# A change to a kernel

A Trainium2 kernel in raw Bass. Each change is traced through the code before it is run; then its result is given, and at the end why.

## The inputs

From the reference program:

~~~python
kernel_name = 'mk_conv_preact_d4_conv_nchw64_2818c5'
~~~

The reference program's inputs, by name, type and shape:

~~~text
x: float32 [8, 64, 96, 96]
L0_conv_W_qkv: float32 [384, 64]
L0_conv_W_out: float32 [64, 128]
L0_conv_b_out: float32 [64]
L0_conv_gamma: float32 [64]
L0_conv_beta: float32 [64]
L1_conv_W_off: float32 [128, 64, 3, 3]
L1_conv_W_conv: float32 [64, 64, 3, 3]
L1_conv_b_conv: float32 [64]
L2_conv_weight: float32 [64, 64, 3, 3]
L2_conv_bias: float32 [64]
L3_conv_weight: float32 [64, 64, 3, 3]
L3_conv_bias: float32 [64]
L3_conv_cm_weight: float32 [27, 72, 3, 3]
L3_conv_cm_bias: float32 [27]
~~~

## The kernel

This version passes the check below. Parts that the changes do not touch are left out, as marked.

~~~python
from contextlib import ExitStack
import concourse.bass as bass
from concourse import mybir
ALU = mybir.AluOpType
ACT = mybir.ActivationFunctionType
AX = mybir.AxisListType
F32 = mybir.dt.float32
I32 = mybir.dt.int32
C = 64
HW = 96
TOK = HW * HW
PAD1 = HW + 2
PAD2 = HW + 4
CHUNK = 1024
NCHUNK = TOK // CHUNK
TILES = TOK // 128
ROWS = 4
RT = HW // ROWS
PAIRS = RT // 2
RN = ROWS * HW
KK = 9
R = 2
DROWS = 8
DN = DROWS * HW
STEP_W = HW + 2 * R - 1
GROUPS = TILES // 2
STEPS = 4
GN = 256
NG = 2
META = 4 * (KK + 4 * KK)
TAB_W = HW + 3
TAB_H = HW + 2
TAB = TAB_H * TAB_W
DIRECTIONS = ((0, 1), (1, -1), (1, 0), (1, 1))
PLANE = 20 * 512
CUT = 80
PIECES = PAD2 * PAD2 // CUT
PARTS = 4
CREDIT = 8
EPS = 1e-5
G_NORM = NCHUNK
G_TAPS = (G_NORM + 1, G_NORM + 1 + 6)
G_CONV = (G_TAPS[1] + 6, G_TAPS[1] + 10)
G_COSINES = G_CONV[1] + 4
G_OFFSETS = G_COSINES + 2
assert G_OFFSETS + PARTS == GROUPS
PLACES = {0: ((), (), (), (), (), ()),
          1: (((0, 0),), (), ((0, 1),), ((0, 2),), ((0, 3),), ((0, None),))}
PART_ORDER = (2, 1, 3, 0)
CONV_PLACES = ((0,), (1, 2), (3, None))
SUM_PLACES = ((0,), (), (), (1,), (), (), (2,), (), (3,), (), (), (None,))
COSINE_PLACES = ((), (0,), (), (), (1,), (), (), (2,), (), (3,), (), (None,))
OFFSET_PLACES = ((0, 1), (2,), (3,))
FAR_BITS = 0x40000000
assert R == 2
class Chain:
    def __init__(self, engine, sem):
        self.engine, self.sem, self.count, self.before = engine, sem, 0, None
    def after(self):
        if self.before is not None:
            self.engine.wait_ge(*self.before)
            self.before = None
        return self.engine
    def own(self, instruction):
        instruction.then_inc(self.sem, 1)
        self.count += 1
        self.before = (self.sem, self.count)
        return self.before
    def named(self, instruction, sem, value):
        instruction.then_inc(sem, 1)
        self.before = (sem, value)
        return self.before
    def at(self, earlier):
        self.engine.wait_ge(*earlier)
        return self.engine
    def restart(self):
        if self.before is not None:
            self.after()
            self.engine.sem_inc(self.sem, 1)
        if self.count:
            self.engine.sem_clear(self.sem)
        self.count = 0
def build(nc, x, Wqkv, Wout, b_out, gamma, beta, Woff, Wconv, b_conv, W2, b2, W3, b3, Wcm, bcm, out):
    NB = x.shape[0]
    NP = NB // 2
    xin = x.rearrange("b c h w -> (b c) (h w)")
    xout = out.rearrange("b c h w -> (b c) (h w)")
    with ExitStack() as ctx:
        def sb(name, shape, dt=F32):
            return ctx.enter_context(nc.sbuf_tensor(name, shape, dt))
        def dram(name, shape):
            return nc.dram_tensor(name, shape, F32, kind="Internal").ap()
        def sem(name):
            s = ctx.enter_context(nc.semaphore(name))
            sems.append(s)
            return s
# ... lines 97 to 105 left out
        T = sb("work", [128, 12 * DN + (DROWS + 2 * R) * STEP_W])
# ... lines 107 to 117 left out
        w2 = sb("w2", [96, 128])
# ... lines 119 to 137 left out
        zero = sb("zero", [128, 512])
        taps = sb("taps", [128, 2 * R + 2])
# ... lines 140 to 142 left out
        metas = sb("metas", [128, 2, META])
        G = sb("gathered_corners", [128, NG, KK, 4 * C])
        V = sb("sampled", [128, 2, KK * C])
        W = sb("weighted_corners", [128, 4, KK * C])
        VT = sb("sampled_by_channel", [128, 2, 5, GN])
        res = sb("res", [128, GN])
        ob = sb("ob", [128, GN])
        ps = ctx.enter_context(nc.psum_tensor("ps", [128, 8, 512], F32))
        setup_dma, setup_pool, setup_v, setup_pe, setup_a = map(sem, ("setup_dma", "setup_pool", "setup_v", "setup_pe", "setup_a"))
        dve_own, act_own = sem("dve_own"), sem("act_own")
# ... lines 153 to 156 left out
        m_mm, m_cp, t1_mm, t1_cp, at_mm, at_cp, y_mm, y_cp = map(sem, (
            "m_mm", "m_cp", "t1_mm", "t1_cp", "at_mm", "at_cp", "y_mm", "y_cp"))
        y_scaled, x1_ready, x1_stored, xn1_ready = map(sem, ("y_scaled", "x1_ready", "x1_stored", "xn1_ready"))
        off_mm, off_read, clipped, parts_x, hats_y, hat_used, u_max, max_tr, deformed = map(sem, (
            "off_mm", "off_read", "clipped", "parts_x", "hats_y", "hat_used", "u_max", "max_tr", "deformed"))
        x1_back, conv_mm, conv_added = map(sem, ("x1_back", "conv_mm", "conv_added"))
        xn2_ready, c2_sum, c2_copied, c2_mm, c2_added = map(sem, ("xn2_ready", "c2_sum", "c2_copied", "c2_mm", "c2_added"))
        x3_stored, xn3_ready = sem("x3_stored"), sem("xn3_ready")
        n_copied, n_squared, n_tr, tab_cp, borders, cst_zeroed = map(sem, (
# ... lines 166 to 174 left out
        meta_loaded = (sem("meta_loaded0"), sem("meta_loaded1"))
        gathered = [sem(f"gathered{i}") for i in range(NG)]
        gather_may_start = sem("gather_may_start")
        weighted, transposed, vt_copied, proj_done, group_added, res_loaded, out_stored = map(sem, (
            "weighted", "transposed", "vt_copied", "proj_done", "group_added", "res_loaded", "out_stored"))
        x_flat1, x_flat2 = R1[:, 0:TOK], R2[:, 0:TOK]
        pad2_1 = R1[:, :].rearrange("p (h w) -> p h w", w=PAD2)
# ... lines 182 to 184 left out
        eq = T[:, 3 * CHUNK:5 * CHUNK]
        eqT = T[:, 5 * CHUNK:7 * CHUNK]
        u_, v_ = T[:, 0:DN], T[:, DN:2 * DN]
        cx = T[:, 2 * DN:6 * DN].rearrange("p (b n) -> p b n", b=4)
        hy = T[:, 6 * DN:8 * DN].rearrange("p (b n) -> p b n", b=2)
        inner, prod, prod2, prod3 = (T[:, q * DN:(q + 1) * DN] for q in range(8, 12))
        steps_x = T[:, 12 * DN:].rearrange("p (h w) -> p h w", w=STEP_W)
        omT = T[:, 0:TILES * 54].rearrange("p (t j) -> p t j", j=54)
        cst_n, cst_0 = (2 * ROWS + 2) * PAD2, TILES * 54
# ... lines 194 to 200 left out
        M = TILES // PARTS * 2 * KK
        coordinate_slots = [R1[:, q * M:(q + 1) * M] for q in range(7)]
        meta_all = R1[:, 7 * M:7 * M + GROUPS * META]
        norm2 = T[0:PIECES, 8000 + 8 * CUT:8000 + 18 * CUT]
        def rows(v):
            return v.rearrange("p (h w) -> p h w", w=HW)
        def setup():
# ... lines 208 to 249 left out
            with nc.Block() as block:
                @block.sync
                def _(sp):
                    for dst, src in loads:
                        sp.dma_start(dst, src).then_inc(setup_dma, 16)
                    sp.wait_ge(setup_v, 1)
                    for dst, src in stores:
                        sp.dma_start(dst, src).then_inc(setup_a, 16)
                    sp.wait_ge(setup_a, 16 * len(stores))
                @block.gpsimd
                def _(pool):
                    chain = Chain(pool, setup_pool)
                    def band(m, size, value, width=128):
                        chain.own(chain.after().memset(m, value))
                        v = m.rearrange("p (g d) -> p g d", d=size)
                        chain.own(chain.after().affine_select(out=v, in_=v, pattern=[[-size, width // size], [0, size]],
                                                              compare_op=ALU.is_ge, fill=0.0, base=0, channel_multiplier=1))
                        chain.own(chain.after().affine_select(out=v, in_=v, pattern=[[size, width // size], [0, size]],
                                                              compare_op=ALU.is_ge, fill=0.0, base=size - 1, channel_multiplier=-1))
# ... lines 269 to 283 left out
                POOL_OPS = 4 * 3 + 6
# ... lines 285 to 380 left out
                def _(sp):
                    for s in sems:
                        sp.sem_clear(s)
        def cosine_weights():
            pieces = []
            for dx in range(3):
                for i in range(2):
                    for dy in range(3):
                        pieces.append((wcs[dx * 8 + i * 4:dx * 8 + i * 4 + 4, dy, 27 * i:27 * i + 27],
                                       Wcm[:, C + 4:C + 8, dy, dx].rearrange("o c -> c o")))
                        for k in range(4):
                            r = 24 + k * 6 + dx * 2 + i
                            pieces.append((wcs[r:r + 1, dy, 27 * i:27 * i + 27],
                                           Wcm[:, C + 3 - k:C + 4 - k, dy, dx].rearrange("o c -> c o")))
            return pieces
        def program(block, p, prepare, sample):
# ... lines 397 to 415 left out
            def conv_rhs(view, border, r, dy, dx, count=ROWS):
                return view[:, bass.ds(r + (border + dy), count), border + dx:border + dx + HW]
            @block.sync
            def _(sp):
                def load_meta(g, slot):
                    sp.dma_start(metas[:, slot, :], meta_before[:, bass.ds(g * META, META)]).then_inc(meta_loaded[slot], 16)
                def load_res(g):
                    sp.dma_start(res[:, :], x3_before[:, bass.ds(g * GN, GN)]).then_inc(res_loaded, 16)
                def store_out(g):
                    sp.wait_ge(group_added, g + 2)
                    sp.dma_start(out_before[:, bass.ds(g * GN, GN)], ob[:, :]).then_inc(out_stored, 16)
                def group(g, e, last=False):
                    load_res(g)
                    if not last:
                        sp.wait_ge(weighted, g * STEPS + CREDIT)
                        load_meta(g + 1, 1 - e)
                    store_out(g)
# ... lines 433 to 450 left out
                def put_tile(t, e):
                    sp.wait_ge(cos_cp, t + 3)
                    for i in range(3):
                        planes = dotd[4 * i:4 * i + 4] if i < 2 else dotd[8:10]
                        of = cs[e][i:128:32] if i < 2 else cs[e][2:4]
                        sp.dma_start(planes[:, bass.ds(t * ROWS + 2, ROWS), 2:2 + HW], rows(of)).then_inc(cos_put[e], 16)
                    sp.wait_ge(tab_cp, t + 1)
                    for i in range(2):
                        src = tabst[:, e, i].rearrange("p r c -> p (r c)")
                        src = bass.AP(src.tensor, src.offset, [list(src.ap[0]), [C, ROWS], [1, 2 * C]])
                        dst = tabp[i, bass.ds(t * ROWS, ROWS), 1:1 + HW, :].rearrange("h w c -> w h c")
                        sp.dma_start(dst, src).then_inc(tab_put[e], 16)
# ... lines 463 to 477 left out
                for k, (sy, sx) in enumerate(DIRECTIONS):
                    shifted = sy * PAD2 + sx
                    sp.dma_start(norm2[:, 2 * CUT:].rearrange("p (i k f) -> p i k f", i=2, f=CUT)[:, :, k, :],
                                 piece(dots_dram[8:10, shifted:shifted + PAD2 * PAD2])).then_inc(dots_loaded, 16)
                sp.dma_start(dots.rearrange("p (k f) -> p k f", f=CUT), piece(dots_dram[0:8, 0:PAD2 * PAD2])).then_inc(dots_loaded, 16)
                sp.wait_ge(tab_cp, RT + 1)
                sp.dma_start(tabp[:, HW:HW + 1, 1:1 + HW, :].rearrange("i h w c -> w i (h c)"),
# ... lines 485 to 489 left out
                def load_cosines(q, e):
                    sp.wait_ge(om_mm, q + 1)
                    r0 = q * (2 * ROWS)
                    run = cst[e][0:24].rearrange("p h w -> p (h w)").shape[1]
                    src = cos_dram[:, bass.ds((r0 + 1) * PAD2 + 1, run)]
                    sp.dma_start(cst[e][0:24].rearrange("p h w -> p (h w)"),
                                 bass.AP(src.tensor, src.offset, [[1, 3], [PAD2 * PAD2, 8], [1, run]])).then_inc(cs_loaded[e], 16)
                    for k, (sy, sx) in enumerate(DIRECTIONS):
                        row = 24 + k * 6
                        src = cos_dram[k:k + 1, bass.ds((r0 + 1 - sy) * PAD2 + (1 - sx), run)]
                        sp.dma_start(cst[e][row:row + 6].rearrange("p h w -> p (h w)"),
                                     bass.AP(src.tensor, src.offset, [[1, 3], [4 * PAD2 * PAD2, 2], [1, run]])).then_inc(cs_loaded[e], 16)
                for h in range(PARTS):
                    g = G_OFFSETS + h
                    for u in range(PAIRS // PARTS):
                        q = h * (PAIRS // PARTS) + u
                        load_cosines(q, q % 2)
                        if sample and u == 0:
# ... lines 508 to 510 left out
                            if g + 1 < GROUPS:
                                sp.wait_ge(weighted, g * STEPS + CREDIT)
                                load_meta(g + 1, (g + 1) % 2)
                if sample:
# ... lines 515 to 525 left out
            def _(pool):
                if not sample:
                    return
                with pool.Fori(0, GROUPS // 2) as j:
                    for e in range(2):
                        idx = metas[:, e, 0:STEPS * KK].bitcast(I32)
                        pool.wait_ge(meta_loaded[e], j * 16 + 16)
                        for s in range(STEPS):
                            pool.wait_ge(weighted, j * (2 * STEPS) + (e * STEPS + s + 1 - NG + CREDIT))
                            pool.sem_inc(gather_may_start, 1)
                            for k in range(KK):
                                pool.indirect_dma_start(
                                    out=G[:, s % NG, k, :], out_offset=None, in_=table,
                                    in_offset=bass.IndirectOffsetOnAxis(ap=idx[:, s * KK + k:s * KK + k + 1], axis=0),
                                ).then_inc(gathered[s % NG], 16)
            @block.vector
            def _(v):
                ch = Chain(v, dve_own)
                def group_norm(q, tiles, eps, affine=False):
# ... lines 545 to 560 left out
                    ch.after()
                    v.nop().then_inc(gn_ready, 1)
                def normalize_lower(out, in_, ready):
                    ch.own(ch.after().tensor_scalar(out[:, HW // 2:, :], in_[:, HW // 2:, :], scale, shift, ALU.mult, ALU.add))
                    ch.after()
                    v.nop().then_inc(ready, 1)
                def zero_border(view, border, side):
                    ch.own(ch.after().memset(view[:, 0:border, :], 0.0))
                    ch.own(ch.after().memset(view[:, side - border:side, :], 0.0))
                    ch.own(ch.after().memset(view[:, border:side - border, 0:border], 0.0))
                    ch.own(ch.after().memset(view[:, border:side - border, side - border:side], 0.0))
                def weigh(g, slot, s, sum_on_pe):
                    b = s % NG
                    v.wait_ge(gathered[b], g * (KK * 16 * STEPS // NG) + KK * 16 * (s // NG + 1))
                    Gs = G[:, b].rearrange("p k (q c) -> p (k q) c", c=C)
                    Gq = G[:, b].rearrange("p k (q c) -> p q k c", c=C)
                    w = metas[:, slot, STEPS * KK + s * 4 * KK:STEPS * KK + (s + 1) * 4 * KK] if isinstance(slot, int) else \
                        metas[:].rearrange("p e m -> p (e m)")[:, bass.ds(slot * META + (STEPS * KK + s * 4 * KK), 4 * KK)]
                    if sum_on_pe:
                        v.wait_ge(transposed, g * STEPS + (s + 2))
                        w4 = w.rearrange("p (k q) -> p q k", q=4).unsqueeze(3).to_broadcast([128, 4, KK, C])
                        ins = ch.after().tensor_tensor(W[:].rearrange("p q (k c) -> p q k c", c=C), Gq, w4, ALU.mult)
                    else:
                        ch.own(ch.after().tensor_tensor(Gs, Gs, w.unsqueeze(2).to_broadcast([128, 4 * KK, C]), ALU.mult))
                        G2 = G[:, b]
                        ch.own(ch.after().tensor_tensor(G2[:, :, 0:2 * C], G2[:, :, 0:2 * C], G2[:, :, 2 * C:4 * C], ALU.add))
                        v.wait_ge(transposed, g * STEPS + (s + 1))
                        ins = ch.after().tensor_tensor(V[:, s % 2].rearrange("p (k c) -> p k c", c=C), G2[:, :, 0:C], G2[:, :, C:2 * C], ALU.add)
                    ch.named(ins, weighted, g * STEPS + (s + 1 + CREDIT))
                def finish(g):
                    v.wait_ge(proj_done, g * 2 + 4)
                    v.wait_ge(res_loaded, g * 16 + 16)
                    v.wait_ge(out_stored, g * 16 + 16)
                    ch.named(ch.after().scalar_tensor_tensor(out=ob[:, :], in0=ps[:, 7, 0:GN], scalar=c_b3, in1=res[:, :], op0=ALU.add, op1=ALU.add),
                              group_added, g + 2)
                def steps_of(g, slot, steps, sum_on_pe=True):
                    if sample:
                        for s in steps:
                            if s is None:
                                finish(g)
                            else:
                                weigh(g, slot, s, sum_on_pe)
                for s_, count in ((y_cp, 1), (off_read, 1), (hat_used, 2), (conv_added, 2), (c2_copied, 4), (c2_added, 4),
                                  (n_tr, 2), (tab_put[0], 32), (tab_put[1], 32), (cos_mm, 2),
                                  (cos_cp, 2), (cos_put[0], 48), (cos_put[1], 48), (om_mm, 2), (om_cp, 2), (om_tr, 2),
                                  (om_tcp, 2), (weighted, CREDIT), (transposed, 2), (vt_copied, 1), (proj_done, 2),
# ... lines 607 to 620 left out
                def stage(c):
                    ch.named(ch.after().tensor_scalar(xs, R1[:, bass.ds(c * CHUNK, CHUNK)], scale, shift, ALU.mult, ALU.add),
                              staged, c + 1)
                def chunk(c, last):
# ... lines 625 to 660 left out
                    if not last:
                        v.wait_ge(y_mm, c + 1)
                        stage(c + 1)
                    v.wait_ge(y_cp, c + 2)
                    for i in range(2):
                        ch.own(ch.after().bn_stats(small[:, 16 + 6 * i:22 + 6 * i], R2[:, bass.ds(c * CHUNK + 512 * i, 512)]))
# ... lines 667 to 684 left out
                ch.after()
                v.nop().then_inc(borders, 1)
                steps_of(G_NORM, G_NORM % 2, (0, 1, 2, 3, None), False)
                v.wait_ge(x1_stored, 16)
                v.wait_ge(xn1_ready, 2)
                zero_border(pad1_2, 1, PAD1)
                ch.after()
                v.nop().then_inc(borders, 1)
                ch.restart()
                nx_b = neg_y[:, :].unsqueeze(1).to_broadcast([128, DROWS, HW])
                for e in range(2):
                    with v.Fori(0, 6) as j:
                        t = j + 6 * e
                        y0 = j * DROWS + 48 * e
                        def place(at):
                            for gi, s in PLACES[tiles_groups[e]][at]:
                                steps_of(j + G_TAPS[e], (j + G_TAPS[e]) % 2, (s,))
# ... lines 702 to 712 left out
                        ch.named(ch.after().scalar_tensor_tensor(out=v3, in0=nx_b, scalar=float(HW - 1), in1=v3, op0=ALU.add, op1=ALU.min),
                                 clipped, t + 1)
                        around = pad2_1[:, bass.ds(y0, DROWS + 2 * R), :]
                        ch.own(v.tensor_tensor(steps_x, around[:, :, 1:], around[:, :, :PAD2 - 1], ALU.subtract))
                        ch.named(ch.after().tensor_reduce(mx, T[:, 0:2 * DN], AX.X, ALU.max, apply_absolute_value=True), u_max, t + 1)
                        place(0)
                        v.wait_ge(max_tr, t + 1)
                        ch.own(ch.after().tensor_reduce(mxrow, ps[0:1, 4, 0:128], AX.X, ALU.max))
                        dst = pad1_2[:, bass.ds(y0 + 1, DROWS), 1:1 + HW]
                        def product(ia, q, to, earlier):
                            if ia == 0:
                                v.wait_ge(parts_x, t * 4 + PART_ORDER.index(q) + 1)
                            return ch.own(ch.at(earlier).tensor_tensor(rows(to), rows(cx[:, q]), steps_x[:, ia:ia + DROWS, q:q + HW], ALU.mult))
                        def combine(to, other, op, earlier):
                            return ch.own(ch.at(earlier).tensor_tensor(to, to, other, op))
                        b0, b1, b2, b3 = inner, prod, prod2, prod3
                        free2 = free3 = ch.before
                        product(0, 2, b0, ch.before)
                        p1 = product(0, 1, b1, free2)
                        for ia in range(2 * R + 1):
                            straight = pad2_1[:, bass.ds(y0 + ia, DROWS), R:R + HW]
                            product(ia, 3, b2, free2)
                            p0 = product(ia, 0, b3, free3)
                            right = combine(rows(b0), straight, ALU.add, p1)
                            far_ones = combine(b2, b3, ALU.subtract, p0)
                            near = combine(b0, b1, ALU.subtract, right)
                            if ia < 2 * R:
                                product(ia + 1, 2, b3, far_ones)
                            whole = combine(b0, b2, ALU.add, near)
                            if ia < 2 * R:
                                p1 = product(ia + 1, 1, b1, near)
                            v.wait_ge(hats_y, t * 5 + (ia + 1))
                            to = dst if ia == 0 else rows(b2)
                            free2 = free3 = ch.named(ch.at(whole).tensor_tensor(to, rows(hy[:, ia % 2]), rows(b0), ALU.mult),
                                                     hat_used, t * 5 + (ia + 1 + 2))
                            if ia > 0:
                                free3 = ch.own(ch.at(free2).tensor_tensor(dst, dst, rows(b2), ALU.add))
                            place(ia + 1)
                            b0, b2, b3 = b3, b0, b2
                        ch.after()
                        v.sem_inc(dve_own, 1)
                        far = v.value_load(mxrow.bitcast(I32))
                        with v.If(far >= FAR_BITS):
                            v.sem_clear(dve_own)
                            cc = Chain(v, dve_own)
                            cc.own(cc.after().tensor_tensor(u3, u3, ny_b, ALU.subtract))
                            cc.own(cc.after().tensor_tensor(v3, v3, nx_b, ALU.subtract))
                            cc.own(cc.after().tensor_copy(dst, zero[:, 0:1].unsqueeze(2).to_broadcast([128, DROWS, HW])))
                            cc.restart()
                            hr, hs = rows(inner), rows(prod)
                            tmp = rows(T[:, 2 * DN:3 * DN])
                            with v.Fori(0, HW) as r:
                                cc.own(cc.after().tensor_scalar(hr, u3, srcpos[:, bass.ds(r, 1)], None, ALU.subtract))
                                cc.own(cc.after().scalar_tensor_tensor(out=hr, in0=hr, scalar=-1.0, in1=hr, op0=ALU.mult, op1=ALU.max))
# ... lines 767 to 769 left out
                                with v.Fori(0, HW) as s:
# ... lines 771 to 776 left out
                                    cc.restart()
                        v.nop().then_inc(deformed, 1)
                        ch.before = None
                        v.sem_clear(dve_own)
# ... lines 781 to 826 left out
                with v.Fori(0, 2) as j:
                    for e in range(12):
                        t = j * 12 + e
                        v.wait_ge(cos_mm, t + 1)
                        for k, (sy, sx) in enumerate(DIRECTIONS):
                            here = pad1_2[:, bass.ds(t * ROWS + 1, ROWS), 1:1 + HW]
                            there = pad1_2[:, bass.ds(t * ROWS + (1 + sy), ROWS), 1 + sx:1 + sx + HW]
                            ins = v.tensor_tensor(rows(pr[e % 2][:, k]), here, there, ALU.mult)
                        ins.then_inc(prods, 1)
                        steps_of(j + G_COSINES, (j + G_COSINES) % 2, COSINE_PLACES[e], False)
                    ch.restart()
# ... lines 838 to 841 left out
                ch.after()
                v.nop().then_inc(cst_zeroed, 1)
                steps_of(G_OFFSETS, G_OFFSETS % 2, OFFSET_PLACES[0], False)
                v.wait_ge(dots_loaded, 96)
# ... lines 846 to 855 left out
                PT, PG = TILES // PARTS, GROUPS // PARTS
# ... lines 857 to 896 left out
            def _(act):
                ch = Chain(act, act_own)
                def affine(out, in_):
                    return nc.scalar.activation(out, in_, ACT.Identity, bias=shift, scale=scale)
                def normalize_upper(out, in_, ready):
                    affine(out[:, :HW // 2, :], in_[:, :HW // 2, :]).then_inc(ready, 1)
                def root(q):
                    act.wait_ge(gn_var, q + 1)
                    nc.scalar.activation(sd, var, ACT.Sqrt).then_inc(gn_sd, 1)
                def turned(g, s):
                    t2, i = s // 2, s % 2
                    if t2 == 0:
                        act.wait_ge(proj_done, g * 2 + (i + 1))
                    act.wait_ge(transposed, g * STEPS + (s + 3))
                    nc.scalar.copy(VT[:, i, 0:4, 128 * t2:128 * t2 + 128], ps[:, 5, :].rearrange("p (k n) -> p k n", k=4))
                    nc.scalar.copy(VT[0:64, i, 4, 128 * t2:128 * t2 + 128], ps[0:64, 6, 0:128]).then_inc(vt_copied, 1)
                def steps_of(g, steps):
                    if sample:
                        for s in steps:
                            if s is not None:
                                turned(g, s)
                if not prepare:
                    with act.Fori(0, GROUPS) as g:
                        steps_of(g, range(STEPS))
                    return
                for i in range(3):
                    act.dma_start(R1[:, 3072 * i:3072 * i + 3072], xp[:, 3072 * i:3072 * i + 3072]).then_inc(x_loaded, 16)
                root(0)
                with act.Fori(0, NCHUNK) as c:
# ... lines 926 to 936 left out
                    for i in range(2):
                        act.wait_ge(q_tr, c * 2 + (i + 1))
                        nc.scalar.copy(half(eqT, i), bank2(i)).then_inc(q_cp, 1)
                    steps_of(c, (2,))
                    act.wait_ge(y_mm, c + 1)
                    nc.scalar.activation(R2[:, bass.ds(c * CHUNK, CHUNK)], bank2(1), ACT.Identity, bias=c_out).then_inc(y_cp, 1)
                    steps_of(c, (3,))
                root(1)
# ... lines 945 to 954 left out
                for e in range(2):
                    with act.Fori(0, 6) as j:
                        t = j + 6 * e
                        def place(at):
                            for gi, s in PLACES[tiles_groups[e]][at]:
                                steps_of(j + G_TAPS[e], (s,))
                        act.wait_ge(clipped, t + 1)
                        for n, q in enumerate(PART_ORDER):
                            end, sign = (q - R + 1, -1.0) if q >= R else (R - q, 1.0)
                            ch.after()
                            ch.own(nc.scalar.activation(cx[:, q], v_, ACT.Relu, bias=taps[:, R - end:R - end + 1], scale=sign))
                            ch.after()
                            ch.named(nc.scalar.activation(cx[:, q], cx[:, q], ACT.Relu, bias=taps[:, 5:6], scale=-1.0), parts_x, t * 4 + (n + 1))
                        for ia in range(2 * R + 1):
                            if ia >= 2:
                                place(ia - 2)
                            act.wait_ge(hat_used, t * 5 + (ia + 1))
                            ch.after()
                            ch.own(nc.scalar.activation(hy[:, ia % 2], u_, ACT.Abs, bias=taps[:, ia:ia + 1]))
                            ch.after()
# ... lines 975 to 986 left out
                with act.Fori(0, 2) as j:
                    for e in range(12):
                        t = j * 12 + e
                        act.wait_ge(c2_sum, t + 1)
                        for r in range(3):
                            p6 = slice(32 * r, 32 * r + 6)
                            ins = nc.scalar.copy(sums[p6, bass.ds(t * ROWS + r, ROWS), :], rows(ps[p6, e % 4, 0:RN]))
                        ins.then_inc(c2_copied, 1)
                        steps_of(j + G_CONV[1], SUM_PLACES[e])
                with act.Fori(0, 2) as j:
# ... lines 997 to 1005 left out
                def feed(t, e):
                    here = pad1_2[:, bass.ds(t * ROWS + 1, ROWS), 1:1 + HW]
                    act.wait_ge(n_tr, t + 1)
                    act.wait_ge(cos_mm, t + 1)
                    nc.scalar.copy(rows(nst[e]), here).then_inc(n_copied, 1)
                    nc.scalar.activation(rows(pr[e][:, 4]), here, ACT.Square).then_inc(n_squared, 1)
                def tabulate(t, e, puts):
                    act.wait_ge(cos_mm, t + 3)
                    act.wait_ge(cos_put[e], puts * 48 + 48)
                    nc.scalar.copy(cs[e], ps[:, e, 0:RN]).then_inc(cos_cp, 1)
                    act.wait_ge(n_tr, t + 3)
                    act.wait_ge(tab_put[e], puts * 32 + 32)
# ... lines 1018 to 1034 left out
                nc.scalar.copy(tabst[:, 0, :, 0, :], carry[:, :, :])
                nc.scalar.copy(tabst[:, 0, :, 1, :], zero[0:HW, 0:2 * C].rearrange("p (i c) -> p i c", i=2)).then_inc(tab_cp, 1)
                act.wait_ge(norm_floor, 1)
                nc.scalar.activation(norm2, norm2, ACT.Sqrt).then_inc(norm_root, 1)
                def biased(q, e):
                    act.wait_ge(om_mm, q + 3)
                    act.wait_ge(om_tr, q + 1)
                    nc.scalar.activation(omt[e], ps[:, e, 0:RN], ACT.Identity, bias=bcm_sb[:, :]).then_inc(om_cp, 1)
                def kept(q, e):
                    act.wait_ge(om_tr, q + 3)
                    nc.scalar.copy(omT[:, bass.ds(q * 6, 6), :].rearrange("p (h a) j -> p h a j", h=2),
                                   ps[:, 2 + e, 0:3 * 128].rearrange("p (a h j) -> p h a j", a=3, h=2)[:, :, :, 0:54]).then_inc(om_tcp, 1)
                def mask(h):
                    act.wait_ge(sig_in, h + 1)
                    nc.scalar.activation(mk, mk, ACT.Sigmoid).then_inc(mask_made, 1)
# ... lines 1050 to 1063 left out
                def group_mean(q, matrix):
                    pe.wait_ge(gn_in, q + 1)
                    pe.matmul(ps[:, 0, 0:2], matrix, st2[:, :], start=True, stop=True).then_inc(gn_avg, 1)
                def project(i):
                    for k in range(5):
                        mm = pe.matmul(ps[64 * i:64 * i + 64, 7, 0:GN], w3[:, k, :], VT[:, i, k, :], start=k == 0, stop=k == 4,
                                       tile_position=(0, 64 * i))
                    mm.then_inc(proj_done, 1)
# ... lines 1072 to 1088 left out
                def steps_of(g, steps, sum_on_pe=True):
                    if sample:
                        for s in steps:
                            if s is not None:
                                turn(g, s, sum_on_pe)
# ... lines 1094 to 1146 left out
                def offset_bank(e, j, b):
                    for k in range(KK):
                        mm = pe.matmul(ps[:, b, 0:RN], woff[:, e, k, :], conv_rhs(pad2_1, 2, j * 16 + 4 * b, k // 3 - 1, k % 3 - 1),
                                       start=k == 0, stop=k == KK - 1)
                    if b == 3:
                        mm.then_inc(off_mm, 1)
                def offset_tile(e, j, following):
                    t = j + 6 * e
                    pe.wait_ge(u_max, t + 1)
                    pe.matmul(ps[0:1, 4, 0:128], mx, ident[:, :], start=True, stop=True).then_inc(max_tr, 1)
                    for at in range(6):
                        for gi, s in PLACES[tiles_groups[e]][at]:
                            steps_of(j + G_TAPS[e], (s,))
                        if at < 4 and following is not None:
                            if at == 0:
                                pe.wait_ge(off_read, t + 2)
                            offset_bank(*following, at)
# ... lines 1164 to 1172 left out
                def conv_quadrants(q):
                    b = 2 * (q % 2)
                    pe.wait_ge(conv_added, q + 1)
                    for k in range(KK):
                        for i in range(2):
                            im = slice(64 * i, 64 * i + 64)
                            for h in range(2):
                                to = slice(64 * h, 64 * h + 64)
                                rhs = conv_rhs(pad1_2, 1, (2 * q + (h + i) % 2) * ROWS, k // 3 - 1, k % 3 - 1)
                                mm = pe.matmul(ps[to, b + i, 0:RN], wconv[im, k, im], rhs[im],
                                               start=k == 0, stop=k == KK - 1, tile_position=(64 * i, 64 * h))
                    mm.then_inc(conv_mm, 1)
# ... lines 1185 to 1240 left out
                def turn_offsets(q, e):
                    pe.wait_ge(om_cp, q + 3)
                    pe.wait_ge(om_tcp, q + 1)
                    for a in range(3):
                        mm = pe.matmul(ps[:, 2 + e, 128 * a:128 * a + 128], omt[e][:, 128 * a:128 * a + 128], ident[:, :],
                                       start=True, stop=True)
                    mm.then_inc(om_tr, 1)
# ... lines 1248 to 1260 left out
                def _(sp):
                    for s in sems:
                        if s not in gathered:
                            sp.sem_clear(s)
                @block.gpsimd
                def _(pool):
                    if sample:
                        for s in gathered:
                            pool.wait_ge(s, KK * 16 * STEPS // NG * GROUPS)
                        pool.dma_reset(range(gathered[0].num, gathered[-1].num + 1))
                        for s in gathered:
                            pool.sem_clear(s)
        stage(0, prepare=True, sample=False)
# ... lines 1274 to 1276 left out
        stage(NP, prepare=False, sample=True)
_INS = ["x", "L0_conv_W_qkv", "L0_conv_W_out", "L0_conv_b_out", "L0_conv_gamma", "L0_conv_beta", "L1_conv_W_off",
        "L1_conv_W_conv", "L1_conv_b_conv", "L2_conv_weight", "L2_conv_bias", "L3_conv_weight", "L3_conv_bias",
        "L3_conv_cm_weight", "L3_conv_cm_bias"]
def kernel(**inputs):
# ... lines 1282 to 1287 left out
    for name in _INS:
        a = _np.ascontiguousarray(inputs[name])
        arrays[f"in_{name}_dram"] = a
        args.append(nc.dram_tensor(f"in_{name}_dram", a.shape, _mybir.dt.from_np(a.dtype), kind="ExternalInput").ap())
    out = nc.dram_tensor("out_0_dram", inputs["x"].shape, _mybir.dt.float32, kind="ExternalOutput").ap()
# ... lines 1293 to 1296 left out
~~~

## The check

Each version is built for the chip and then run in the instruction-level simulator with its race detector on. The run must end, and the outputs must be finite and agree with the reference within bounds. A version can fail by a data race, a semaphore race, a deadlock, NaN or inf, wrong values, a read of memory that it has not written, or a refusal by the build. The simulator fills memory that was never written with NaN and refuses most reads of bytes that still belong to an earlier tile.

## Change 1, to the kernel above

~~~diff
--- before.py
+++ after.py
@@ -28,6 +28,7 @@
 GN = 256
 NG = 2
 META = 4 * (KK + 4 * KK)
+WTS = STEPS * 4 * KK
 TAB_W = HW + 3
 TAB_H = HW + 2
 TAB = TAB_H * TAB_W
@@ -46,7 +47,6 @@
 assert G_OFFSETS + PARTS == GROUPS
 PLACES = {0: ((), (), (), (), (), ()),
           1: (((0, 0),), (), ((0, 1),), ((0, 2),), ((0, 3),), ((0, None),))}
-PART_ORDER = (2, 1, 3, 0)
 CONV_PLACES = ((0,), (1, 2), (3, None))
 SUM_PLACES = ((0,), (), (), (1,), (), (), (2,), (), (3,), (), (), (None,))
 COSINE_PLACES = ((), (0,), (), (), (1,), (), (), (2,), (), (3,), (), (None,))
@@ -143,6 +143,7 @@
         metas = sb("metas", [128, 2, META])
         G = sb("gathered_corners", [128, NG, KK, 4 * C])
         V = sb("sampled", [128, 2, KK * C])
+        wact = sb("weights_of_group", [128, WTS])
         W = sb("weighted_corners", [128, 4, KK * C])
         VT = sb("sampled_by_channel", [128, 2, 5, GN])
         res = sb("res", [128, GN])
@@ -159,6 +160,7 @@
         y_scaled, x1_ready, x1_stored, xn1_ready = map(sem, ("y_scaled", "x1_ready", "x1_stored", "xn1_ready"))
         off_mm, off_read, clipped, parts_x, hats_y, hat_used, u_max, max_tr, deformed = map(sem, (
             "off_mm", "off_read", "clipped", "parts_x", "hats_y", "hat_used", "u_max", "max_tr", "deformed"))
+        steps_made, chosen_free, defaults = map(sem, ("steps_made", "chosen_free", "defaults"))
         x1_back, conv_mm, conv_added = map(sem, ("x1_back", "conv_mm", "conv_added"))
         xn2_ready, c2_sum, c2_copied, c2_mm, c2_added = map(sem, ("xn2_ready", "c2_sum", "c2_copied", "c2_mm", "c2_added"))
         x3_stored, xn3_ready = sem("x3_stored"), sem("xn3_ready")
@@ -175,6 +177,7 @@
         meta_loaded = (sem("meta_loaded0"), sem("meta_loaded1"))
         gathered = [sem(f"gathered{i}") for i in range(NG)]
         gather_may_start = sem("gather_may_start")
+        lower_weighed = sem("lower_weighed")
         weighted, transposed, vt_copied, proj_done, group_added, res_loaded, out_stored = map(sem, (
             "weighted", "transposed", "vt_copied", "proj_done", "group_added", "res_loaded", "out_stored"))
         x_flat1, x_flat2 = R1[:, 0:TOK], R2[:, 0:TOK]
@@ -185,9 +188,10 @@
         eq = T[:, 3 * CHUNK:5 * CHUNK]
         eqT = T[:, 5 * CHUNK:7 * CHUNK]
         u_, v_ = T[:, 0:DN], T[:, DN:2 * DN]
-        cx = T[:, 2 * DN:6 * DN].rearrange("p (b n) -> p b n", b=4)
+        near_w, far_w, right = (T[:, q * DN:(q + 1) * DN] for q in range(2, 5))
         hy = T[:, 6 * DN:8 * DN].rearrange("p (b n) -> p b n", b=2)
-        inner, prod, prod2, prod3 = (T[:, q * DN:(q + 1) * DN] for q in range(8, 12))
+        near = [T[:, q * DN:(q + 1) * DN] for q in (8, 9)]
+        far = [T[:, q * DN:(q + 1) * DN] for q in (10, 11)]
         steps_x = T[:, 12 * DN:].rearrange("p (h w) -> p h w", w=STEP_W)
         omT = T[:, 0:TILES * 54].rearrange("p (t j) -> p t j", j=54)
         cst_n, cst_0 = (2 * ROWS + 2) * PAD2, TILES * 54
@@ -581,7 +585,13 @@
                         w4 = w.rearrange("p (k q) -> p q k", q=4).unsqueeze(3).to_broadcast([128, 4, KK, C])
                         ins = ch.after().tensor_tensor(W[:].rearrange("p q (k c) -> p q k c", c=C), Gq, w4, ALU.mult)
                     else:
-                        ch.own(ch.after().tensor_tensor(Gs, Gs, w.unsqueeze(2).to_broadcast([128, 4 * KK, C]), ALU.mult))
+                        if prepare:
+                            ch.own(ch.after().tensor_tensor(Gs, Gs, w.unsqueeze(2).to_broadcast([128, 4 * KK, C]), ALU.mult))
+                        else:
+                            upper = G[:, b].rearrange("p k (q c) -> p k q c", c=C)[:, :, 0:2, :]
+                            w2 = w.rearrange("p (k q) -> p k q", q=4)[:, :, 0:2].unsqueeze(3).to_broadcast([128, KK, 2, C])
+                            ch.own(ch.after().tensor_tensor(upper, upper, w2, ALU.mult))
+                            v.wait_ge(lower_weighed, g * STEPS + (s + 1))
                         G2 = G[:, b]
                         ch.own(ch.after().tensor_tensor(G2[:, :, 0:2 * C], G2[:, :, 0:2 * C], G2[:, :, 2 * C:4 * C], ALU.add))
                         v.wait_ge(transposed, g * STEPS + (s + 1))
@@ -600,7 +610,7 @@
                                 finish(g)
                             else:
                                 weigh(g, slot, s, sum_on_pe)
-                for s_, count in ((y_cp, 1), (off_read, 1), (hat_used, 2), (conv_added, 2), (c2_copied, 4), (c2_added, 4),
+                for s_, count in ((y_cp, 1), (off_read, 1), (hat_used, 2), (chosen_free, 1), (conv_added, 2), (c2_copied, 4), (c2_added, 4),
                                   (n_tr, 2), (tab_put[0], 32), (tab_put[1], 32), (cos_mm, 2),
                                   (cos_cp, 2), (cos_put[0], 48), (cos_put[1], 48), (om_mm, 2), (om_cp, 2), (om_tr, 2),
                                   (om_tcp, 2), (weighted, CREDIT), (transposed, 2), (vt_copied, 1), (proj_done, 2),
@@ -713,54 +723,53 @@
                         ch.named(ch.after().scalar_tensor_tensor(out=v3, in0=nx_b, scalar=float(HW - 1), in1=v3, op0=ALU.add, op1=ALU.min),
                                  clipped, t + 1)
                         around = pad2_1[:, bass.ds(y0, DROWS + 2 * R), :]
-                        ch.own(v.tensor_tensor(steps_x, around[:, :, 1:], around[:, :, :PAD2 - 1], ALU.subtract))
+                        ch.named(v.tensor_tensor(steps_x, around[:, :, 1:], around[:, :, :PAD2 - 1], ALU.subtract), steps_made, t + 1)
                         ch.named(ch.after().tensor_reduce(mx, T[:, 0:2 * DN], AX.X, ALU.max, apply_absolute_value=True), u_max, t + 1)
                         place(0)
                         v.wait_ge(max_tr, t + 1)
                         ch.own(ch.after().tensor_reduce(mxrow, ps[0:1, 4, 0:128], AX.X, ALU.max))
                         dst = pad1_2[:, bass.ds(y0 + 1, DROWS), 1:1 + HW]
-                        def product(ia, q, to, earlier):
+                        def row_weight(ia, earlier):
+                            v.wait_ge(hats_y, t * 5 + (ia + 1))
+                            to = dst if ia == 0 else rows(near[ia % 2])
+                            return ch.named(ch.at(earlier).tensor_tensor(to, rows(hy[:, ia % 2]), rows(near[ia % 2]), ALU.mult),
+                                            hat_used, t * 5 + (ia + 1 + 2))
+                        def accumulate(ia, earlier):
+                            ch.named(ch.at(earlier).tensor_tensor(dst, dst, rows(near[ia % 2]), ALU.add), chosen_free, t * 4 + (ia + 1))
+                        ch.after()
+                        whole = weighted_row = None
+                        for ia in range(2 * R + 1):
+                            n, f = near[ia % 2], far[ia % 2]
+                            straight = pad2_1[:, bass.ds(y0 + ia, DROWS), R:R + HW]
+                            v.wait_ge(defaults, t * 5 + (ia + 1))
+                            ch.own(v.nop())
+                            f_chosen = ch.own(v.copy_predicated(rows(f), rows(right).bitcast(I32), steps_x[:, ia:ia + DROWS, R + 1:R + 1 + HW]))
+                            n_chosen = ch.own(v.copy_predicated(rows(n), rows(right).bitcast(I32), steps_x[:, ia:ia + DROWS, R:R + HW]))
+                            if ia > 0:
+                                weighted_row = row_weight(ia - 1, whole)
                             if ia == 0:
-                                v.wait_ge(parts_x, t * 4 + PART_ORDER.index(q) + 1)
-                            return ch.own(ch.at(earlier).tensor_tensor(rows(to), rows(cx[:, q]), steps_x[:, ia:ia + DROWS, q:q + HW], ALU.mult))
-                        def combine(to, other, op, earlier):
-                            return ch.own(ch.at(earlier).tensor_tensor(to, to, other, op))
-                        b0, b1, b2, b3 = inner, prod, prod2, prod3
-                        free2 = free3 = ch.before
-                        product(0, 2, b0, ch.before)
-                        p1 = product(0, 1, b1, free2)
-                        for ia in range(2 * R + 1):
-                            straight = pad2_1[:, bass.ds(y0 + ia, DROWS), R:R + HW]
-                            product(ia, 3, b2, free2)
-                            p0 = product(ia, 0, b3, free3)
-                            right = combine(rows(b0), straight, ALU.add, p1)
-                            far_ones = combine(b2, b3, ALU.subtract, p0)
-                            near = combine(b0, b1, ALU.subtract, right)
-                            if ia < 2 * R:
-                                product(ia + 1, 2, b3, far_ones)
-                            whole = combine(b0, b2, ALU.add, near)
-                            if ia < 2 * R:
-                                p1 = product(ia + 1, 1, b1, near)
-                            v.wait_ge(hats_y, t * 5 + (ia + 1))
-                            to = dst if ia == 0 else rows(b2)
-                            free2 = free3 = ch.named(ch.at(whole).tensor_tensor(to, rows(hy[:, ia % 2]), rows(b0), ALU.mult),
-                                                     hat_used, t * 5 + (ia + 1 + 2))
-                            if ia > 0:
-                                free3 = ch.own(ch.at(free2).tensor_tensor(dst, dst, rows(b2), ALU.add))
+                                v.wait_ge(parts_x, t + 1)
+                            f_part = ch.own(ch.at(f_chosen).tensor_tensor(f, far_w, f, ALU.mult))
+                            if ia > 1:
+                                accumulate(ia - 1, weighted_row)
+                            n_part = ch.own(ch.at(n_chosen).tensor_tensor(n, near_w, n, ALU.mult))
+                            f_whole = ch.own(ch.at(f_part).tensor_tensor(rows(f), rows(f), straight, ALU.add))
+                            whole = ch.own(ch.at(f_whole).tensor_tensor(n, n, f, ALU.add))
                             place(ia + 1)
-                            b0, b2, b3 = b3, b0, b2
+                        weighted_row = row_weight(2 * R, whole)
+                        accumulate(2 * R, weighted_row)
                         ch.after()
                         v.sem_inc(dve_own, 1)
-                        far = v.value_load(mxrow.bitcast(I32))
-                        with v.If(far >= FAR_BITS):
+                        largest = v.value_load(mxrow.bitcast(I32))
+                        with v.If(largest >= FAR_BITS):
                             v.sem_clear(dve_own)
                             cc = Chain(v, dve_own)
                             cc.own(cc.after().tensor_tensor(u3, u3, ny_b, ALU.subtract))
                             cc.own(cc.after().tensor_tensor(v3, v3, nx_b, ALU.subtract))
                             cc.own(cc.after().tensor_copy(dst, zero[:, 0:1].unsqueeze(2).to_broadcast([128, DROWS, HW])))
                             cc.restart()
-                            hr, hs = rows(inner), rows(prod)
-                            tmp = rows(T[:, 2 * DN:3 * DN])
+                            hr, hs = rows(near_w), rows(far_w)
+                            tmp = rows(right)
                             with v.Fori(0, HW) as r:
                                 cc.own(cc.after().tensor_scalar(hr, u3, srcpos[:, bass.ds(r, 1)], None, ALU.subtract))
                                 cc.own(cc.after().scalar_tensor_tensor(out=hr, in0=hr, scalar=-1.0, in1=hr, op0=ALU.mult, op1=ALU.max))
@@ -916,8 +925,27 @@
                             if s is not None:
                                 turned(g, s)
                 if not prepare:
+                    def weigh_lower(g, s):
+                        b = s % NG
+                        act.wait_ge(gathered[b], g * (KK * 16 * STEPS // NG) + KK * 16 * (s // NG + 1))
+                        if s == 0:
+                            weights = metas[:].rearrange("p e m -> p (e m)")[:, bass.ds(g % 2 * META + STEPS * KK, WTS)]
+                            ch.after()
+                            ch.own(nc.scalar.copy(wact[:, :], weights))
+                            ch.after()
+                        for k in range(KK):
+                            for q in range(2, 4):
+                                corner = G[:, b, k, C * q:C * q + C]
+                                n = (s * KK + k) * 4 + q
+                                ins = nc.scalar.activation(corner, corner, ACT.Identity, bias=zero[:, 0:1], scale=wact[:, n:n + 1])
+                        ins.then_inc(lower_weighed, 1)
                     with act.Fori(0, GROUPS) as g:
-                        steps_of(g, range(STEPS))
+                        for s in range(STEPS):
+                            weigh_lower(g, s)
+                            if s > 0:
+                                turned(g, s - 1)
+                        turned(g, STEPS - 1)
+                        ch.restart()
                     return
                 for i in range(3):
                     act.dma_start(R1[:, 3072 * i:3072 * i + 3072], xp[:, 3072 * i:3072 * i + 3072]).then_inc(x_loaded, 16)
@@ -959,15 +987,32 @@
                             for gi, s in PLACES[tiles_groups[e]][at]:
                                 steps_of(j + G_TAPS[e], (s,))
                         act.wait_ge(clipped, t + 1)
-                        for n, q in enumerate(PART_ORDER):
-                            end, sign = (q - R + 1, -1.0) if q >= R else (R - q, 1.0)
-                            ch.after()
-                            ch.own(nc.scalar.activation(cx[:, q], v_, ACT.Relu, bias=taps[:, R - end:R - end + 1], scale=sign))
-                            ch.after()
-                            ch.named(nc.scalar.activation(cx[:, q], cx[:, q], ACT.Relu, bias=taps[:, 5:6], scale=-1.0), parts_x, t * 4 + (n + 1))
+                        def default_neighbours(ia):
+                            if ia == 0:
+                                act.wait_ge(steps_made, t + 1)
+                                act.wait_ge(chosen_free, t * 4 + 1)
+                            elif ia == 2:
+                                act.wait_ge(hat_used, t * 5 + 3)
+                            elif ia > 2:
+                                act.wait_ge(chosen_free, t * 4 + (ia - 1))
+                            nc.scalar.mul(rows(near[ia % 2]), steps_x[:, ia:ia + DROWS, R - 1:R - 1 + HW], -1.0)
+                            nc.scalar.mul(rows(far[ia % 2]), steps_x[:, ia:ia + DROWS, R - 2:R - 2 + HW], -1.0).then_inc(defaults, 1)
+                        ch.after()
+                        ch.own(nc.scalar.activation(right, v_, ACT.Relu))
+                        ch.after()
+                        ch.own(nc.scalar.activation(right, right, ACT.Abs))
+                        default_neighbours(0)
+                        ch.own(nc.scalar.activation(near_w, v_, ACT.Abs))
+                        ch.after()
+                        ch.own(nc.scalar.activation(far_w, near_w, ACT.Relu, bias=taps[:, 3:4]))
+                        ch.own(nc.scalar.activation(near_w, near_w, ACT.Relu, bias=taps[:, 5:6], scale=-1.0))
+                        ch.after()
+                        ch.named(nc.scalar.activation(near_w, near_w, ACT.Identity, bias=taps[:, 5:6], scale=-1.0), parts_x, t + 1)
+                        default_neighbours(1)
                         for ia in range(2 * R + 1):
                             if ia >= 2:
                                 place(ia - 2)
+                                default_neighbours(ia)
                             act.wait_ge(hat_used, t * 5 + (ia + 1))
                             ch.after()
                             ch.own(nc.scalar.activation(hy[:, ia % 2], u_, ACT.Abs, bias=taps[:, ia:ia + 1]))
~~~

### Trace

1. Hunks in order.
- `WTS` = 4*4*9 = 144; `PART_ORDER` goes.
- `wact` [128,144] fp32 is new, 576 bytes per partition.
- Semaphores `steps_made, chosen_free, defaults, lower_weighed` are new.
- T blocks are renamed: `near_w, far_w, right` are blocks 2-4, `hy` 6-7, `near` 8-9, `far` 10-11. `cx`, `inner`, `prod*` go.
- `weigh`: without prepare, VectorE weighs corners 0-1 and waits for `lower_weighed`.
- The seed list gains `(chosen_free, 1)`.
- VectorE tile loop: four products become two predicated copies, two multiplies and two adds; the far branch gets new scratch.
- ScalarE non-prepare: `weigh_lower` and an interleaved `turned`.
- ScalarE tile loop: default neighbours and two weights, `parts_x` once per tile.

2. Space and names. `wact` adds 576 bytes; the total cannot be formed because buffers are left out. The visible uses of the old T names are all replaced. The far branch's left-out lines are shown as unchanged. `w2` inside `weigh` is local to that function. `far = v.value_load` becomes `largest`, so `far` remains the outer list in the VectorE function. Nothing visible fails to resolve.

3. Arithmetic. `steps_x` column q is pad[q+1]-pad[q]. For v > 0 the sample is straight + min(v,1)*s[R] + relu(v-1)*s[R+1]; for v < 0 it uses -s[R-1] and -s[R-2]. The predicate is `right` = |relu(v)|, nonzero bits only where v > 0. The old hat uses imply taps[3] = -1 and taps[5] = 1, so `far_w` = relu(|v|-1) and `near_w` = 1-relu(1-|v|) = min(|v|,1). Slices run 0:96 up to 3:99, and STEP_W is 99. The values agree.

4. Operands. The mask is an int32 view of fp32 with shape [128,8,96]; data and destination have that shape, and all start at partition 0. `scale=wact[:, n:n+1]` and `bias=zero[:, 0:1]` are [128,1] operands, which the Trainium skill allows for an ACTIVATE. In `weigh_lower` the metas slice starts at g%2*180+36 and has length 144, ending on 180. No operand is out of range.

5. Counts of `chosen_free`. The seed is 1. `accumulate(ia)` runs for ia 1..4 and names t*4+2 .. t*4+5. ScalarE waits t*4+1 at ia 0, which covers the whole previous tile; t*4+2 at ia 3 is `accumulate(1)`, the last reader of near[1]; t*4+3 at ia 4 is `accumulate(2)`, the last reader of near[0]. At ia 2 the wait is `hat_used` t*5+3, which is `row_weight(0)`, the last reader of near[0]. Each far buffer is read last by `whole`, which comes earlier. `defaults` gives five per tile, matching t*5+ia+1.

6. Can the tile loop close a cycle? VectorE at ia 1 needs defaults 2 and hats_y 1; ScalarE supplies both before it waits for row 0. VectorE at ia 2 issues row 1 and `accumulate(1)`, which free default 3 and hat 3. At ia 3 it issues row 2 and `accumulate(2)`, which free default 4 and hat 4. The tail row needs hats_y 5, whose hat waits for `hat_used` t*5+5, given by row 2 in ia 3. Nothing points backwards.

7. Sampling inside that loop, kind 1. VectorE weighs s = 0,1,2,3 at places 0,2,3,4 and finishes at 5. ScalarE turns s=0 before default 2 and s=1 before default 4. `finish` now stands before the tail row, but hat 4 needs only row 2, so ScalarE can go past its loop to any remaining turns. The lines after its loop and in `turn` are left out. The visible order does not deadlock.

8. VectorE dataflow. `f_part` waits for `f_chosen`, `n_part` for `n_chosen`, `f_whole` for `f_part`, and `whole` for `f_whole`, which is later than `n_part`. `accumulate(ia-1)` waits for its row, which follows the previous accumulate to `dst`. `parts_x` is waited before the first multiply. `right` is issued before the muls that increment `defaults`, and ScalarE is a strict FIFO.

9. The nop: `ch.own(v.nop())`. Take count c before ia 0: nop c+1, copies c+2 and c+3, multiplies c+4 and c+5, `f_whole` c+6, `whole` c+7. At ia 1 the nop is numbered c+8 and no `ch.after()` precedes it where `place` is empty. Could its increment arrive before that of `whole`, so that `row_weight(0, whole)` waiting c+7 is met early? The Trainium skill says a nop is handled by the sequencer, which waits only for earlier instructions to be dispatched. By that reading the wait can be met by the wrong increment. Elsewhere, `ch.after()` precedes `v.nop().then_inc(borders, 1)`. Against this, the wait for `defaults` stands in front of this nop, with two predicated copies behind it, and whether the simulator lets a nop overtake is not shown. This stays open.

10. ScalarE `near_w`. `far_w` reads `near_w`, and the next activation overwrites `near_w` with no `ch.after()` between. It is a write after read on one strict FIFO engine at the same positions; every read-after-write there has its wait. The removed VectorE code did wait for such reuse, e.g. `product(ia + 1, 2, b3, far_ones)`. Whether the detector demands it on ScalarE is not settled by the printed lines.

11. Cross-engine reuse. ScalarE rewrites `right` and `near_w` after `clipped`, which VectorE raises after the prior tile's `ch.after()`. VectorE rewrites `steps_x` only after all five defaults of the old tile. The far branch uses blocks 2-4 when ScalarE has already given `parts_x` and all defaults. These are ordered.

12. `weigh_lower`. The thresholds are VectorE's own: g*288+144*(s//2+1). Corners 2-3 are disjoint from `upper`, and the add waits for `lower_weighed` g*4+s+1; one increment per step matches. G is regathered only after `weighted`, which follows that add. Metas reuse also waits for `weighted`, after ScalarE's copy at s 0. `wact` is rewritten after `turned(g,3)`, whose `transposed` wait depends on the last weighted corner. `ch.restart()` clears `act_own` after its value 1 was waited for. The VectorE non-prepare call is left out, including its `sum_on_pe`; this step rests on the branch beside the changed one.

13. Non-prepare progress. ScalarE does lower 0, lower 1, turn 0, lower 2, turn 1, lower 3, turn 2, turn 3. Gather 2 needs only weighted 0, and a second transpose that needs `vt_copied` gets it from turn 0, which does not wait for step 2. Progress holds on the visible lines.

14. Weighing. Counts, buffers and arithmetic close. The riskiest new accesses are the read of `near` by `row_weight` after an owned nop, and the `near_w` overwrite. The second rests on ScalarE's FIFO order; the first is a possible semaphore race that rests on how the nop is ordered. A pass is somewhat more likely, with a semaphore race as the leading alternative.

Verdict before the run: it passes the check (chance of passing: 60 in 100).

### Result

The version failed with a data race.

~~~text
RaceCondition: Single-core race (core 0)
READ(work) without proper synchronization with prior op WRITE(work) which is DVE instruction #430, but this READ is only synchronized with DVE instructions through #429.
Prior Instruction I-1478 : DVE TensorTensor wait:S[dve_own]>=9 out=[dt.float32@work_set+6144:[[10404, 128], [1, 768]]] in=[dt.float32@work_set+6144:[[10404, 128], [1, 768]], dt.float32@work_set+7680:[[10404, 128], [1, 768]]] op=AluOpType.add  update:S[dve_own]++1
Current Instruction I-1487 : DVE TensorTensor out=[dt.float32@region2_set:R[DVE_tmp_1496][[9604, 128], [98, 8], [1, 96]]] in=[dt.float32@work_set+4608:[[10404, 128], [1, 768]], dt.float32@work_set+6144:[[10404, 128], [1, 768]]] op=AluOpType.mult  update:S[hat_used]++1
~~~

## Trying a fix

Step 9 found it. I-1478, DVE #430, is `whole` at ia 0; its wait for 9 makes it number 10. The nop is 11, so I-1487, `row_weight(0, whole)`, is ordered only through #429. The nop needs `ch.after()` first; other printed nops have it.

~~~diff
--- before.py
+++ after.py
@@ -743,5 +743,5 @@
                             straight = pad2_1[:, bass.ds(y0 + ia, DROWS), R:R + HW]
                             v.wait_ge(defaults, t * 5 + (ia + 1))
-                            ch.own(v.nop())
+                            ch.own(ch.after().nop())
                             f_chosen = ch.own(v.copy_predicated(rows(f), rows(right).bitcast(I32), steps_x[:, ia:ia + DROWS, R + 1:R + 1 + HW]))
                             n_chosen = ch.own(v.copy_predicated(rows(n), rows(right).bitcast(I32), steps_x[:, ia:ia + DROWS, R:R + HW]))
~~~

The nop's increment can now come only after `whole` has completed, or after the last sampling instruction, which itself waited for `whole`. Counts stay as they were. The added wait names only earlier VectorE work, so it closes no cycle. The `near_w` overwrite precedes `parts_x`, and the failing run likely got past it. Left-out lines and later stages, `weigh_lower` among them, may still hide a second fault. Chance of passing: 84 in 100.

The patched version passed the check.

The pass confirms the fault and its place. The patch cures it but adds more order than needed: the two `copy_predicated` now also wait for `whole`, whose buffers they do not touch. A bare `v.nop()` without `ch.own` would, on the printed lines, remove the early increment without adding that wait; it was not tried. The patched version was not run on a chip.

## Why change 1 failed

The deciding rule is in the Trainium skill's PSUM page: a nop is handled by the sequencer, which waits for earlier instructions to be dispatched, not completed. Before the change every printed increment of `dve_own` in the loop over `ia` sat on a datapath instruction, so a count named one of them.

The chip is unclear: the false wait is real, but two `copy_predicated` stand between writer and reader, and the skill's VectorE page says one intervening DVE op removed the stale read in the cases measured.

The trace in hindsight. Step 9 had the exact numbering and then left it open with "whether the simulator lets a nop overtake is not shown". The rule it had just cited settles the matter: an increment on a nop with no covering wait or drain before it is no completion signal. Its counter-arguments fail: the wait for `defaults` concerns ScalarE, which at ia 1 does not wait for `whole`, and the two copies behind the nop are not waited for before `row_weight`. The printed `ch.after()` before `v.nop().then_inc(borders, 1)` showed the discipline that was missing.

Step 8 passed over `row_weight`'s own wait. Step 14 then forecast a pass over an open fault, and named a semaphore race where the checker reports the unordered memory access.

Step 10's doubt about the overwrite of `near_w` did not become a failure: the patched version keeps those lines and passes.

To carry over. When a nop, or another instruction that the sequencer executes itself, is made to increment a semaphore that datapath instructions also count on, check each later wait for a value that its early increment could supply while the instruction meant is still running.
